# A change to a kernel

A Trainium2 kernel in raw Bass. Each change is traced through the code before it is run; then its result is given, and at the end why.

## The inputs

The reference program's inputs, by name, type and shape:

~~~text
x: float32 [64, 32, 512]
cond_128: float32 [64, 128]
fside_S_0: float32 [32]
L0_cond_W0: float32 [128, 128]
L0_cond_b0: float32 [128]
L0_cond_W1: float32 [128, 128]
L0_cond_b1: float32 [128]
L0_cond_W2: float32 [128, 8]
L0_cond_b2: float32 [8]
L0_cond_weight: float32 [8, 32, 32, 1]
L0_cond_bias_k: float32 [8, 32]
L0_ffn_W_gate: float16 [1792, 512]
L0_ffn_W_up: float16 [1792, 512]
L0_ffn_W_down: float16 [512, 1792]
L1_cond_weight: float32 [32, 8, 9]
L1_cond_c_weight: float32 [32, 128]
L1_ffn_W_base: float32 [512, 512]
L1_ffn_b_base: float32 [512]
L1_ffn_W_router: float32 [8, 512]
L1_ffn_A_stack: float32 [8, 16, 512]
L1_ffn_B_stack: float32 [8, 512, 16]
L2_cond_W0: float32 [128, 128]
L2_cond_b0: float32 [128]
L2_cond_W1: float32 [128, 128]
L2_cond_b1: float32 [128]
L2_cond_W2: float32 [128, 8]
L2_cond_b2: float32 [8]
L2_cond_weight: float32 [8, 32, 32, 1]
L2_cond_bias_k: float32 [8, 32]
L2_ffn_router_weight: float32 [64, 512]
L2_ffn_router_bias: float32 [64]
L2_ffn_expert_bias: float32 [64, 512]
L3_cond_W0: float32 [128, 128]
L3_cond_b0: float32 [128]
L3_cond_W1: float32 [128, 128]
L3_cond_b1: float32 [128]
L3_cond_W2: float32 [128, 8]
L3_cond_b2: float32 [8]
L3_cond_weight: float32 [8, 32, 32, 1]
L3_cond_bias_k: float32 [8, 32]
L3_ffn_weight: float32 [512, 512]
L3_ffn_bias: float32 [512]
L3_ffn_gate_w: float32 [8, 512]
L3_ffn_in_channel_scale: float32 [8, 512]
L3_ffn_out_channel_scale: float32 [8, 512]
~~~

## The kernel

This version passes the check below. Parts that the changes do not touch are left out, as marked.

~~~python
from contextlib import ExitStack
import concourse.bass as bass
from concourse import mybir
F32 = mybir.dt.float32
F32R = mybir.dt.float32r
ALU = mybir.AluOpType
ACT = mybir.ActivationFunctionType
AX = mybir.AxisListType.X
P = 128
D = 512
S = D // P
ROWS = 32
NB = 64
TB = P // ROWS
NT = NB // TB
GT = 4
G = NT // GT
GB = GT * TB
TOK = GT * P
K = 8
# ... lines 21 to 26 left out
E2 = 64
LOWEST = -3.0e38
E3 = 8
NPAD = 96
TAPS, PAD = 9, 4
CB = 3
ds = bass.ds
def build(nc, A, out):
    ctx = ExitStack()
    with ctx:
        def sb(name, shape, dt=F32):
            return ctx.enter_context(nc.sbuf_tensor(name, shape, dt))
        def sem(name):
            return ctx.enter_context(nc.semaphore(name))
# ... lines 41 to 46 left out
        x_all = sb("x_all", [P, NT, D])
        xs = sb("xs", [P, GT, D])
        cT = sb("cT", [P, S, TOK])
        c_hi = sb("c_hi", [P, S, TOK], F32R)
        c_lo = sb("c_lo", [P, S, TOK], F32R)
        with ExitStack() as first:
            def sb0(name, dt):
                return first.enter_context(nc.sbuf_tensor(name, [P, 2, TOK], dt))
            silu, hff, h_hi, h_lo = sb0("silu", F32), sb0("hff", F32), sb0("h_hi", F32R), sb0("h_lo", F32R)
        c_hi_odd = sb("c_hi_odd", [P, S, TOK], F32R)
        c_lo_odd = sb("c_lo_odd", [P, S, TOK], F32R)
        agg = sb("agg", [P, 3, NT, ROWS])
        prod = sb("prod", [P, GT, K, ROWS])
        blk = sb("blk", [P, GT, P])
        bias_bc = sb("bias_bc", [P, TOK])
# ... lines 62 to 65 left out
        pack_b = sb("pack_b", [NB, 3 * K + P + NT * K + ROWS])
        b2, selrep, jmask, fside = views(pack_b, 3 * K, P, NT * K, ROWS)
        pack_c = sb("pack_c", [P, 3 * K * ROWS + 3 * ROWS + TB + P + ROWS])
        wk, kbias, bmask, ident, cwT = views(pack_c, 3 * K * ROWS, 3 * ROWS, TB, P, ROWS)
# ... lines 70 to 76 left out
        btab = sb("btab", [NB, 4, ROWS])
# ... lines 78 to 82 left out
        stat = sb("stat", [P, 4, GT])
# ... lines 84 to 86 left out
            wl0 = first.enter_context(nc.sbuf_tensor("wl0", [P, M, 2 * S * P + D], F32R))
        lg = sb("lg", [P, GT, E2])
        ex = sb("ex", [P, GT, E2])
        rest = sb("rest", [P, GT, E2])
        logit = sb("logit", [P, GT, E2])
        war = sb("war", [P, S, AR])
        wbase = sb("wbase", [P, S, D])
        wlb = sb("wlb", [P, D])
        bbase = sb("bbase", [P, D])
        hm = sb("hm", [P, GT, P])
# ... lines 97 to 103 stand in the diff
        inc3 = sb("inc3", [P, D])
        outc3 = sb("outc3", [P, D])
        t1 = sb("t1", [P, GT, D])
        osc = sb("osc", [P, GT, D])
        wcat = sb("wcat", [P, GT, P])
        rcat = sb("rcat", [P, GT, P])
        eb_hi = sb("eb_hi", [P, D], F32R)
        eb_lo = sb("eb_lo", [P, D], F32R)
        sgn = sb("sgn", [P, S, D], F32R)
# ... lines 113 to 124 stand in the diff
        s_pack_b = sem("s_pack_b")
        s_pack_c = sem("s_pack_c")
        s_pack_d = sem("s_pack_d")
        s_x = sem("s_x")
# ... lines 129 to 131 left out
        s_weights23 = sem("s_weights23")
# ... lines 133 to 144 left out
        s_mix0 = sem("s_mix0")
        s_blk_half = sem("s_blk_half")
        s_bias_mm = sem("s_bias_mm")
        s_btab = sem("s_btab")
# ... lines 149 to 156 stand in the diff
        s_product = [sem(f"s_product{i}") for i in range(4)]
        s_x_new = [sem(f"s_x_new{i}") for i in range(4)]
        s_c_hi = sem("s_c_hi")
        s_c_lo_even = sem("s_c_lo_even")
# ... lines 161 to 166 left out
        s_h_lo = sem("s_h_lo")
# ... lines 168 to 170 left out
        s_hm = sem("s_hm")
        s_hm_turned = sem("s_hm_turned")
        s_hmT = sem("s_hmT")
        s_base_bias = sem("s_base_bias")
# ... lines 175 to 189 stand in the diff
        s_rcat = sem("s_rcat")
        s_rcat_turned = sem("s_rcat_turned")
        s_wT3 = sem("s_wT3")
        s_in_scale = sem("s_in_scale")
# ... lines 194 to 198 left out
        s_scaled_lo_odd = sem("s_scaled_lo_odd")
        s_bias3 = sem("s_bias3")
        s_rescaled = sem("s_rescaled")
        s_tail = sem("s_tail")
# ... lines 203 to 209 stand in the diff
        def _(sp):
            xd = A["x"].rearrange("(j p) n -> p j n", p=P)
            od = out.rearrange("(j p) n -> p j n", p=P)
            sp.dma_start(pack_a[:], A["pack_a"]).then_inc(s_pack_a, 16)
            sp.dma_start(pack_d[:], A["pack_d"]).then_inc(s_pack_d, 16)
# ... lines 215 to 225 stand in the diff
                    sp.wait_ge(s_cond_mm[1], g * GT)
                for s in range(S):
                    for b in range(TB):
# ... lines 229 to 239 stand in the diff
            sp.wait_ge(s_slice[M - 1], 16)
            sp.dma_start(x_all[:], xd).then_inc(s_x, 16)
            sp.dma_start(wconv[:], A["wconv"]).then_inc(s_wconv, 16)
            for g in range(1, G):
                bias(0, g)
                sp.wait_ge(s_cond_mm[0], g * S)
                sp.dma_start(xs[:], xd[:, g * GT:(g + 1) * GT, :]).then_inc(s_staged[0], 16)
                if g == 1:
                    sp.wait_ge(s_pad, 1)
                    regroup(0)
            bias(1, 0)
            sp.wait_ge(s_up, G * M)
# ... lines 252 to 264 stand in the diff
            for g in range(G):
                for j in range(g * GT, (g + 1) * GT):
                    sp.wait_ge(s_x_new[3], j + 1)
                    if j == NT - 1:
                        sp.wait_ge(s_tail, 1)
                    sp.dma_start(od[:, j, :], x_all[:, j, :]).then_inc(s_out, 16)
            sp.wait_ge(s_out, 16 * NT)
        @block.gpsimd
        def _(pool):
            pool.memset(stg[:, :, 0:P + 2:P + 1], 0.0).then_inc(s_pad, 1)
            def weights(m0, m1):
                for m in range(m0, m1):
                    pool.dma_start(wl0[:, m, :], A["wl0"][m]).then_inc(s_slice[m], 16)
# ... lines 278 to 282 left out
            def mix(i, q):
                a = att_bc[:, i, q * GT * K:(q + 1) * GT * K].rearrange("p (j k) -> p j k", k=K)
                step(pool.tensor_tensor(prod[:], a.unsqueeze(3).broadcast_to([P, GT, K, ROWS]),
                                        wk[:, i].unsqueeze(1).broadcast_to([P, GT, K, ROWS]), ALU.mult))
                for n in (4, 2):
                    step(pool.tensor_tensor(prod[:, :, 0:n], prod[:, :, 0:n], prod[:, :, n:2 * n], ALU.add))
                step(pool.tensor_tensor(agg[:, i, q * GT:(q + 1) * GT], prod[:, :, 0], prod[:, :, 1], ALU.add))
            def split_c(g):
                for s in (0, 2):
                    pool.wait_ge(s_c_hi, S * g + s + 1)
                    pool.tensor_tensor(c_lo[:, s], cT[:, s], c_hi[:, s].bitcast(F32), ALU.subtract).then_inc(s_c_lo_even, 1)
            def block_diagonal(l, g):
                if not isinstance(g, int) or g > 0:
                    pool.wait_ge(s_cond_mm[l], g * S)
                elif l > 0:
                    pool.wait_ge(s_cond_mm[{2: 0, 3: 2}[l]], G * S)
                pool.tensor_tensor(blk[:].rearrange("p j (b o) -> p j b o", b=TB),
                                   agg[:, COND[l], ds(g * GT, GT)].unsqueeze(2).broadcast_to([P, GT, TB, ROWS]),
                                   bmask.unsqueeze(1).unsqueeze(3).broadcast_to([P, GT, TB, ROWS]),
                                   ALU.mult).then_inc(s_blk[l], 1)
# ... lines 303 to 306 left out
            pool.tensor_tensor(terms.rearrange("p (b o) -> p b o", o=ROWS),
                               attT[:, 0, 0:GB].unsqueeze(2).broadcast_to([P, GB, ROWS]),
                               kbias[:, 0:ROWS].unsqueeze(1).broadcast_to([P, GB, ROWS]), ALU.mult).then_inc(s_terms, 1)
# ... lines 310 to 317 left out
            with pool.Fori(1, G) as g:
                block_diagonal(0, g)
                split_c(g)
            block_diagonal(2, 0)
            def base_bias(g):
                pool.wait_ge(s_weights1, 64)
                pool.wait_ge(s_staged[1], STG * (g + 1))
                xg = x_all[:, ds(g * GT, GT), :]
# ... lines 326 to 332 stand in the diff
            pool.tensor_tensor(eb_lo[:], eb2[:], eb_hi[:].bitcast(F32), ALU.subtract).then_inc(s_w_lo, 1)
            pool.wait_ge(s_w_lo, 1)
            for n, (w, src) in enumerate(((in_w, inc3), (out_w, outc3))):
                pool.tensor_tensor(w[half:P], src[half:P], w[half:P].bitcast(F32), ALU.subtract).then_inc(s_w_lo, 1)
                pool.wait_ge(s_w_lo, n + 2)
# ... lines 338 to 353 stand in the diff
                    pool.wait_ge(s_scaled_hi, S * g + s + 1)
                    pool.tensor_tensor(lo[:, s], cT[:, s], hi[:, s].bitcast(F32), ALU.subtract).then_inc(s_scaled_lo_even, 1)
            def bias_3(g):
                pool.wait_ge(s_cond_mm[3], S * (g + 1))
                xg = x_all[:, g * GT:(g + 1) * GT, :]
                pool.tensor_tensor(xg, xg, bias3[:].unsqueeze(1).broadcast_to([P, GT, D]), ALU.add).then_inc(s_bias3, 1)
            def finish_3(g, js):
                pool.wait_ge(s_bias3, g + 1)
                for j in js:
                    pool.wait_ge(s_rescaled, g * GT + j + 1)
                    xg = x_all[:, g * GT + j, :]
                    pool.tensor_tensor(xg, xg, t1[:, j], ALU.add).then_inc(s_x_new[3], 1)
            block_diagonal(3, 1)
            split_x(0)
            bias_3(0)
            for g in range(G - 1):
                if g + 2 < G:
                    block_diagonal(3, g + 2)
# ... lines 372 to 377 left out
            pool.tensor_tensor(x_all[:, NT - 1, 0:D // 2], x_all[:, NT - 1, 0:D // 2], t1[:, GT - 1, 0:D // 2],
                               ALU.add).then_inc(s_x_new[3], 1)
        @block.tensor
        def _(pe):
            def mm(o, l, r, start=True, stop=True):
                return pe.matmul(o, l, r, start=start, stop=stop)
            def cols(j):
                return slice(j * P, (j + 1) * P)
            pe.wait_ge(s_pack_a, 16)
            for i in range(3):
                mm(bank(i)[:, 0:NB], net_w0[:, i * HID:(i + 1) * HID], condT).then_inc(s_mlp, 1)
            pe.wait_ge(s_pack_d, 16)
            for i in range(3):
                pe.wait_ge(s_gelu, i + 1)
                mm(bank(3 + i)[:, 0:NB], net_w1[:, i * HID:(i + 1) * HID], h1[:, i]).then_inc(s_mlp, 1)
            for i in range(3):
                pe.wait_ge(s_gelu, 3 + i + 1)
                mm(bank(6)[0:NB, i * K:(i + 1) * K], h2[:, i], net_w2[:, i * K:(i + 1) * K]).then_inc(s_mlp, 1)
            pe.wait_ge(s_set, 2)
            for n in range(5):
                mm(bank(7)[:, 0:P], ones[:], ones[:])
            pe.wait_ge(s_att, 7)
            mm(bank(3)[:, 0:NT * K], selrep, att_m[:, 0]).then_inc(s_att_spread, 1)
            pe.wait_ge(s_pack_c, 16)
            pe.transpose(bank(0)[:, 0:NB], att_m[:, 0], ident[0:NB, 0:NB]).then_inc(s_att_turned, 1)
            pe.wait_ge(s_att, 9)
            mm(bank(2)[:, 0:2 * NT * K], selrep, att_m[:, 1:3].rearrange("b i n -> b (i n)")).then_inc(s_att_spread, 1)
            for i in (1, 2):
                ins = pe.transpose(bank(1)[:, (i - 1) * NB:i * NB], att_m[:, i], ident[0:NB, 0:NB])
            ins.then_inc(s_att_turned, 1)
            pe.wait_ge(s_terms, 1)
            mm(bank(0), ones[:], terms).then_inc(s_bias0, 1)
            def nothing():
# ... lines 411 to 422 stand in the diff
                for s, b in enumerate(banks):
                    before[s]()
                    cond_chunk(l, g, s, b)
            def gate_up(g, m):
# ... lines 427 to 431 left out
                for u, done in ((0, s_gate), (1, s_up)):
# ... lines 433 to 436 left out
                    for c, s in passes:
# ... lines 438 to 441 left out
                        first, last = s == 0 and c is c_hi, s == S - 1 and c is c_lo
                        ins = mm(bank(b + u), wl0[:, m, cols(u * S + s)], c[:, s], first, last)
                    ins.then_inc(done, 1)
            def down(g, m):
                pe.wait_ge(s_h_lo, g * M + m + 1)
                w = wl0[:, m, 2 * S * P:2 * S * P + D]
                for j in range(GT):
                    mm(bank(j), h_hi[:, m % 2, cols(j)], w, start=m == 0, stop=False)
                    ins = mm(bank(j), h_lo[:, m % 2, cols(j)], w, start=False, stop=m == M - 1)
                    if m == M - 1:
                        ins.then_inc(s_product[0], 1)
            def conv(g, j):
                if j == 0:
                    pe.wait_ge(s_staged[1], STG * (g + 1))
                for b in range(TB):
                    for c in range(CB):
                        ins = mm(bank(4 + j)[:, cols(b)], stg[:, j * TB + b, c:c + P], wconv[:, c],
                                 start=c == 0, stop=c == CB - 1)
                ins.then_inc(s_cond_mm[1], 1)
            def layer0(g, more):
# ... lines 462 to 466 left out
                if more:
                    cond(0, g + 1, UPPER, [nothing, nothing, lambda: pe.wait_ge(s_h, g * M + M), nothing])
# ... lines 469 to 475 left out
            pe.wait_ge(s_staged[0], 16)
            for ready, js in ((s_blk_half, (0, 1)), (s_blk[0], (2, 3))):
                pe.wait_ge(ready, 1)
                for s in range(S):
                    for j in js:
                        ins = mm(bank(4 + s)[:, cols(j)], xs[:, j, cols(s)], blk[:, j])
                    if 3 in js:
                        ins.then_inc(s_cond_mm[0], 1)
            pe.wait_ge(s_attT, 2)
            for l, i in COND.items():
                mm(bank(1)[0:NB, l * ROWS:(l + 1) * ROWS], attT[:, i], kbias[:, i * ROWS:(i + 1) * ROWS])
            mm(bank(1)[0:NB, ROWS:2 * ROWS], condT, cwT).then_inc(s_bias_mm, 1)
            with pe.Fori(0, G - 1) as g:
                layer0(g, True)
            layer0(G - 1, False)
            def lora_a_router(g):
                pe.wait_ge(s_weights1, 64)
                pe.wait_ge(s_cT[1], GT * g + GT)
                for j in range(GT):
                    for s in range(S):
                        ins = mm(bank(4 + j)[:, 0:AR], cT[:, s, cols(j)], war[:, s], s == 0, s == S - 1)
                ins.then_inc(s_lora_a, 1)
            def base(g):
                for j in range(GT):
                    for s in range(S):
                        mm(bank(j), cT[:, s, cols(j)], wbase[:, s], s == 0, False)
            def turn_hm(g):
                for j in range(GT):
                    ins = pe.transpose(bank(4)[:, cols(j)], hm[:, j], ident)
                ins.then_inc(s_hm_turned, 1)
            def lora_b(g):
                pe.wait_ge(s_hmT, g + 1)
                for j in range(GT):
                    mm(bank(j), hmT[:, cols(j)], wlb[:], False, True).then_inc(s_product[1], 1)
            def layer1(g, more):
                base(g)
                pe.wait_ge(s_hm, g + 1)
                if more:
                    for j in range(GT - 1):
                        conv(g + 1, j)
                    pe.wait_ge(s_cT[1], GT * (g + 1) + 1)
                    turn_hm(g)
                    conv(g + 1, GT - 1)
                    lora_b(g)
                    lora_a_router(g + 1)
                else:
# ... lines 522 to 560 stand in the diff
                    for s in range(S):
                        ins = mm(bank(4)[:, j * P:j * P + NPAD], cT[:, s, cols(j)], wr3[:, s], s == 0, s == S - 1)
                ins.then_inc(s_router3, 1)
            def sign_product(g, j, chunks=range(S)):
                hi, lo = halves(g)
                if chunks[0] == 0:
                    pe.wait_ge(s_osc, GT * g + j + 1)
                passes = [(part, s) for s in chunks for part in (hi, lo)]
                if j == 0:
                    passes = [(part, s) for part in (hi, lo) for s in chunks]
                for part, s in passes:
# ... lines 572 to 575 left out
                    first, last = s == 0 and part is hi, s == S - 1 and part is lo
                    ins = mm(bank(j), part[:, s, cols(j)], sgn[:, s], first, last)
                if last:
                    ins.then_inc(s_product[3], 1)
            def turn_routing(g):
                pe.wait_ge(s_rcat, g + 1)
                for j in range(GT):
                    ins = pe.transpose(bank(5)[:, cols(j)], rcat[:, j], ident)
# ... lines 584 to 595 stand in the diff
            def cond3(g):
                cond(3, g, UPPER, [(lambda s=s: pe.wait_ge(s_scaled, S * (g - 1) + s + 1)) for s in range(S)])
            lora_a_router(0)
            pe.wait_ge(s_x_new[0], G * GT)
# ... lines 600 to 609 stand in the diff
            turn_routing(0)
            in_scales(0)
            out_scales(0, (0, 1))
            for s in LATE:
# ... lines 614 to 631 left out
        def _(act):
            def copy(o, i):
                return act.activation(o, i, ACT.Copy)
            act.dma_start(pack_b[:], A["pack_b"]).then_inc(s_pack_b, 16)
# ... lines 636 to 638 left out
            for n, dst in enumerate((h1, h2)):
                for i in range(3):
                    at = 3 * n + i
                    act.wait_ge(s_mlp, at + 1)
                    act.activation(dst[:, i], bank(at)[:, 0:NB], ACT.Gelu, bias=net_b[:, at:at + 1]).then_inc(s_gelu, 1)
# ... lines 644 to 651 left out
            copy(bias_bc[:], bank(0)).then_inc(s_bias_bc[0], 16)
# ... lines 653 to 655 left out
            def split_c(g):
                for s in range(S):
                    act.wait_ge(s_cT[0], S * g + s + 1)
                    copy(c_hi[:, s], cT[:, s]).then_inc(s_c_hi, 1)
            def layer0(g, more):
# ... lines 661 to 666 left out
                if more:
                    split_c(g + 1)
            split_c(0)
            act.wait_ge(s_bias_mm, 1)
            copy(btab[:].rearrange("b l o -> b (l o)"), bank(1)[0:NB, 0:4 * ROWS]).then_inc(s_btab, 1)
# ... lines 672 to 678 stand in the diff
            act.activation(sgn[:], wsg[:], ACT.Sign).then_inc(s_w_hi, 1)
            def exp(s_ready, s_done, g, width):
                act.wait_ge(s_ready, g + 1)
                act.activation(ex[:, :, 0:width], lg[:, :, 0:width], ACT.Exp).then_inc(s_done, 1)
            with act.Fori(0, G) as g:
# ... lines 684 to 706 stand in the diff
                copy(wT[:], bank(5)).then_inc(s_wT3, 1)
                def high(n):
                    act.wait_ge(s_scaled, S * g + n + 1)
                    copy(halves(g)[0][:, n], cT[:, n]).then_inc(s_scaled_hi, 1)
# ... lines 711 to 721 left out
        def _(dve):
            def tt(o, a, b, op):
                return dve.tensor_tensor(o, a, b, op)
# ... lines 725 to 729 left out
            tt(flat, bank(6)[0:NB, 0:3 * K], b2, ALU.add).then_inc(s_att, 1)
            dve.wait_ge(s_att, 1)
            dve.tensor_reduce(st0[:, 0], att[:], AX, ALU.max).then_inc(s_att, 1)
            dve.wait_ge(s_att, 2)
            tt(att[:], att[:], st0[:, 0].unsqueeze(2).broadcast_to([NB, 3, K]), ALU.subtract).then_inc(s_att, 1)
            dve.wait_ge(s_aexp, 1)
            dve.tensor_reduce(st0[:, 0], att[:], AX, ALU.add).then_inc(s_att, 1)
            dve.wait_ge(s_att, 4)
            dve.reciprocal(st0[:, 1], st0[:, 0]).then_inc(s_att, 1)
            dve.wait_ge(s_att, 5)
            tt(att[:], att[:], st0[:, 1].unsqueeze(2).broadcast_to([NB, 3, K]), ALU.mult).then_inc(s_att, 1)
            dve.wait_ge(s_att, 6)
            for i in range(3):
                tt(att_m[:, i].rearrange("b (j k) -> b j k", k=K), jmask.rearrange("b (j k) -> b j k", k=K),
                   att[:, i].unsqueeze(1).broadcast_to([NB, NT, K]), ALU.mult).then_inc(s_att, 1)
            dve.wait_ge(s_pack_c, 16)
            dve.wait_ge(s_att_spread, 1)
            for n in range(2):
                js = slice(n * GT // 2, (n + 1) * GT // 2)
                a = bank(3)[:, 0:GT * K].rearrange("p (j k) -> p j k", k=K)[:, js]
                half = [P, GT // 2, K, ROWS]
                tt(prod0[:, js], a.unsqueeze(3).broadcast_to(half), wk[:, 0].unsqueeze(1).broadcast_to(half),
                   ALU.mult).then_inc(s_mix0, 1)
                dve.wait_ge(s_mix0, 2 * n + 1)
                dve.tensor_reduce(agg[:, 0, js], prod0[:, js].rearrange("p j k o -> p j o k"), AX, ALU.add).then_inc(s_mix0, 1)
                dve.wait_ge(s_mix0, 2 * n + 2)
# ... lines 756 to 766 stand in the diff
                for j in range(GT):
                    dve.wait_ge(s_cond_mm[1], GT * g + j + 1)
                    o = cT[:, :, j * P:(j + 1) * P].rearrange("p s (b o) -> p b s o", o=ROWS)
                    tt(o, bank(4 + j).rearrange("p (b s o) -> p b s o", b=TB, s=S),
                       v[:, j * TB:(j + 1) * TB].unsqueeze(2).broadcast_to([P, TB, S, ROWS]), ALU.add).then_inc(s_cT[1], 1)
            def residual(l, g):
                for j in range(GT):
                    dve.wait_ge(s_product[l], GT * g + j + 1)
                    xt = x_all[:, ds(g * GT + j, 1), :]
                    tt(xt, xt, bank(j).unsqueeze(1), ALU.add).then_inc(s_x_new[l], 1)
            def split_c(g):
                for s in (1, 3):
                    dve.wait_ge(s_c_hi, S * g + s + 1)
                    tt(c_lo[:, s], cT[:, s], c_hi[:, s].bitcast(F32), ALU.subtract).then_inc(s_c_lo_odd, 1)
            def layer0(g, more):
                for m in range(M):
# ... lines 783 to 785 left out
                    tt(hff[:, m % 2], silu[:, m % 2], bank(5 + 2 * (m % 2)), ALU.mult).then_inc(s_h, 1)
                    dve.wait_ge(s_h_hi, n + 1)
                    tt(h_lo[:, m % 2], hff[:, m % 2], h_hi[:, m % 2].bitcast(F32), ALU.subtract).then_inc(s_h_lo, 1)
                if more:
                    cond(0, g + 1, UPPER)
# ... lines 791 to 795 left out
            cond(0, 0, UPPER)
            split_c(0)
            dve.wait_ge(s_btab, 1)
            tt(btab[:, 1], btab[:, 1], fside, ALU.add).then_inc(s_btab, 1)
            with dve.Fori(0, G - 1) as g:
                layer0(g, True)
            layer0(G - 1, False)
            def bc(v, n):
                return v.unsqueeze(2).broadcast_to([P, GT, n])
            def alone():
                dve.memset(scrap[:], 0.0)
            def linker(base, per, g):
                n = [0]
                def link(ins, apart=False):
                    n[0] += 1
                    ins.then_inc(s_dve_step, 1)
                    dve.wait_ge(s_dve_step, base + per * g + n[0])
                    if apart:
# ... lines 814 to 820 stand in the diff
                link = linker(0, PER1, g)
                e, c = ex[:, :, 0:E1], lg[:, :, 0:E1]
                head = ps[:, 4:8, E1 * RANK:AR]
                dve.wait_ge(s_lora_a, g + 1)
                link(dve.tensor_reduce(stat[:, 0], head, AX, ALU.max))
                tt(c, head, bc(stat[:, 0], E1), ALU.subtract).then_inc(s_shifted1, 1)
                dve.wait_ge(s_exp1, g + 1)
                alone()
                for j in range(GT):
                    ins = dve.max(m8[:, j], ex[:, j, 0:E1])
                link(ins)
                link(dve.tensor_copy(t8[:, :, 0:TOP1], m8[:, :, 0:TOP1]), True)
                for j in range(GT):
                    ins = dve.match_replace(rest[:, j, 0:E1], t8[:, j], ex[:, j, 0:E1], 0.0)
                link(ins)
                link(tt(stat[:, 1], m8[:, :, 0], m8[:, :, 1], ALU.add))
                link(tt(c, e, rest[:, :, 0:E1], ALU.subtract))
                link(dve.reciprocal(stat[:, 2], stat[:, 1]))
                link(dve.tensor_scalar(stat[:, 2], stat[:, 2], LORA_SCALE, None, ALU.mult))
                link(tt(c, c, bc(stat[:, 2], E1), ALU.mult))
                assert link.count[0] == PER1
                h = ps[:, 4:8, 0:E1 * RANK].rearrange("p j (e r) -> p j e r", r=RANK)
                tt(hm[:].rearrange("p j (e r) -> p j e r", r=RANK), h,
                   c.unsqueeze(3).broadcast_to([P, GT, E1, RANK]), ALU.mult).then_inc(s_hm, 1)
            dve.memset(t8[:], -1.0).then_inc(s_set, 1)
            dve.wait_ge(s_set, 3)
            with dve.Fori(0, G - 1) as g:
# ... lines 848 to 851 left out
            route1(G - 1)
            cond(2, 0, SPARING)
            dve.wait_ge(s_base_bias, G)
# ... lines 855 to 863 stand in the diff
                tt(lg[:], logit[:], bc(m8[:, :, 0], E2), ALU.subtract).then_inc(s_shifted2, 1)
# ... lines 865 to 895 stand in the diff
                lt = bank(4).rearrange("p (j e) -> p j e", j=GT)[:, :, 0:E3]
                e = ex[:, :, 0:E3]
                link(dve.tensor_reduce(stat[:, 0], lt, AX, ALU.max))
                tt(lg[:, :, 0:E3], lt, bc(stat[:, 0], E3), ALU.subtract).then_inc(s_shifted3, 1)
                dve.wait_ge(s_exp3, g + 1)
                link(dve.tensor_reduce(stat[:, 1], e, AX, ALU.add))
                link(dve.reciprocal(stat[:, 2], stat[:, 1]))
                link(tt(e, e, bc(stat[:, 2], E3), ALU.mult))
                r4 = rcat[:].rearrange("p j (q k) -> p j q k", q=4)
                for q in (0, 2):
                    ins = dve.tensor_copy(r4[:, :, q, 0:E3].bitcast(F32R), e)
                link(ins)
                link(tt(r4[:, :, 1, 0:E3], e, r4[:, :, 0, 0:E3], ALU.subtract))
                assert link.count[0] == PER3
                tt(r4[:, :, 3, 0:E3], e, r4[:, :, 0, 0:E3], ALU.subtract).then_inc(s_rcat, 1)
            def scale_in(g, chunks):
                for s in chunks:
                    dve.wait_ge(s_in_scale, S * g + s + 1)
                    tt(cT[:, s], cT[:, s], bank(4 + s if g else IN_BANKS0[s]), ALU.mult).then_inc(s_scaled, 1)
            def split_x(g, s):
                hi, lo = halves(g)
                dve.wait_ge(s_scaled_hi, S * g + s + 1)
                tt(lo[:, s], cT[:, s], hi[:, s].bitcast(F32), ALU.subtract).then_inc(s_scaled_lo_odd, 1)
            def scale_out(g, js):
                for j in js:
                    dve.wait_ge(s_product[3], GT * g + j + 1)
                    if g:
# ... lines 923 to 934 stand in the diff
                route3(g)
                if g:
                    scale_out(g - 1, range(1, GT - 1))
# ... lines 938 to 950 left out
            tt(x_all[:, NT - 1, D // 2:D], x_all[:, NT - 1, D // 2:D], t1[:, GT - 1, D // 2:D], ALU.add).then_inc(s_tail, 1)
def kernel(**inputs):
# ... lines 953 to 956 left out
    def cols(a):
        return a.reshape(*a.shape[:-1], P, S).swapaxes(-1, -2).reshape(a.shape)
    def rows(a):
        return a.reshape(P, S, a.shape[-1])
    def everywhere(a):
        return np.broadcast_to(a, (P, *a.shape))
# ... lines 963 to 969 left out
    b2 = np.broadcast_to(np.concatenate([v[c + "b2"] for c in conds]), (NB, 3 * K))
    wk = np.stack([np.tile(v[c + "weight"][..., 0].transpose(2, 0, 1), (TB, 1, 1)) for c in conds], 1)
    kbias = np.stack([np.tile(v[c + "bias_k"], (NT, 1)) for c in conds], 1)
    bmask = np.repeat(np.eye(TB, dtype=np.float32), ROWS, 0)
    selrep = np.zeros((NB, TB, ROWS), np.float32)
# ... lines 975 to 978 left out
    wconv = np.zeros((S, ROWS, CB, S, ROWS), np.float32)
    ig = cw.shape[1]
    for r in range(S):
        for tap in range(TAPS):
            at = r + tap - PAD + S
            for o in range(ROWS):
# ... lines 985 to 992 left out
    dn = cols(np.ascontiguousarray(v["L0_ffn_W_down"].T)).reshape(M, P, D)
# ... lines 994 to 996 left out
    host = {
        "x": cols(v["x"].reshape(NB * ROWS, D)),
        "pack_a": beside(v["cond_128"].T, *nets("W0"), *nets("b0"), *nets("b1")),
        "pack_d": beside(*nets("W1"), *nets("W2")),
        "pack_b": beside(b2, selrep, jmask, np.broadcast_to(v["fside_S_0"], (NB, ROWS))),
        "pack_c": beside(wk, kbias, bmask, np.eye(P, dtype=np.float32), v["L1_cond_c_weight"].T),
        "bbase": everywhere(cols(v["L1_ffn_b_base"])), "wl0": np.concatenate([gu, dn], 2),
        "wconv": wconv.reshape(P, CB, P), "wbase": cols(rows(v["L1_ffn_W_base"].T)), "war": rows(a_r.T),
        "wlb": cols(v["L1_ffn_B_stack"].transpose(0, 2, 1).reshape(E1 * RANK, D)),
        "wr2": padded(rows(v["L2_ffn_router_weight"].T), NPAD), "rb2": everywhere(v["L2_ffn_router_bias"]),
        "eb2": np.tile(cols(v["L2_ffn_expert_bias"]), (2, 1)),
        "wr3": padded(rows(v["L3_ffn_gate_w"].T), NPAD),
# ... lines 1009 to 1022 left out
~~~

## The check

Each version is built for the chip and then run in the instruction-level simulator with its race detector on. The run must end, and the outputs must be finite and agree with the reference within bounds. A version can fail by a data race, a semaphore race, a deadlock, NaN or inf, wrong values, a read of memory that it has not written, or a refusal by the build. The simulator fills memory that was never written with NaN and refuses most reads of bytes that still belong to an earlier tile. The race detector takes semaphore waits and drains, with what follows from them, as order. Queue order serves between TensorE's matmuls and transposes, except in the row-tile case below; on another engine it does not order a compute instruction's write after an earlier compute instruction's read, whatever the distance. It also counts as data races, when nothing orders them, two engines on one PSUM bank and 32-partition quadrant, reads included; two matmuls from different row tiles of one tiling mode into one bank and quadrant; and two Pool instructions in which different Q7 cores both read or both write the same 16 partitions, the cores being counted from each operand's start partition. A wait on an engine's compute instruction covers its earlier compute instructions. Most reads of SBUF or PSUM bytes last written under another tensor's name are refused, padding included.

## Change 1, to the kernel above

~~~diff
--- before.py
+++ after.py
@@ -97,7 +97,6 @@
         hmT = sb("hmT", [P, TOK])
         wr2 = sb("wr2", [P, S, NPAD])
         wr3 = sb("wr3", [P, S, NPAD])
-        rb2 = sb("rb2", [P, E2])
         eb2 = sb("eb2", [P, D])
         wsg = sb("wsg", [P, S, D])
         bias3 = sb("bias3", [P, D])
@@ -113,12 +112,24 @@
         in_w = sb("in_w", [P, D], F32R)
         out_w = sb("out_w", [P, D], F32R)
         wT = sb("wT", [P, TOK], F32R)
+        bias_odd = sb("bias_odd", [P, TOK])
+        lgT2 = sb("lgT2", [P, 2 * P])
+        rbT = sb("rbT", [P, 1])
+        tsum = sb("tsum", [P, 2, GT])
         bias_dram = nc.dram_tensor("bias_dram", (NB, 4, ROWS), F32).ap()
         ps = ctx.enter_context(nc.psum_tensor("ps", [P, 8, 512], F32))
         def bank(i):
             return ps[:, i, :]
         def halves(g):
             return (c_hi_odd, c_lo_odd) if g % 2 else (c_hi, c_lo)
+        def cT2(g):
+            return xs if g % 2 else cT
+        def bias_of(l, g):
+            return bias_odd if l >= 2 and g % 2 else bias_bc
+        def bias_sem(l, g):
+            if l < 2:
+                return s_bias_bc[l], 16 * (g + 1)
+            return (s_bias_odd if g % 2 else s_bias_even)[l], 16 * (g // 2 + 1)
         terms = silu[:, 0]
         prod0 = hff[:].rearrange("p b (j k o) -> p (b j) k o", k=K, o=ROWS)
         s_pack_a = sem("s_pack_a")
@@ -149,8 +160,10 @@
         s_bias_dram = sem("s_bias_dram")
         s_dve_step = sem("s_dve_step")
         s_pool_step = sem("s_pool_step")
-        s_staged = [sem(f"s_staged{i}") for i in range(4)]
-        s_bias_bc = [sem(f"s_bias_bc{i}") for i in range(4)]
+        s_staged = [sem(f"s_staged{i}") for i in range(2)]
+        s_bias_bc = [sem(f"s_bias_bc{i}") for i in range(2)]
+        s_bias_even = {l: sem(f"s_bias_even{l}") for l in (2, 3)}
+        s_bias_odd = {l: sem(f"s_bias_odd{l}") for l in (2, 3)}
         s_blk = [sem(f"s_blk{i}") for i in range(4)]
         s_cond_mm = [sem(f"s_cond_mm{i}") for i in range(4)]
         s_cT = [sem(f"s_cT{i}") for i in range(4)]
@@ -175,15 +188,16 @@
         s_w_hi = sem("s_w_hi")
         s_w_lo = sem("s_w_lo")
         s_router2 = sem("s_router2")
+        s_lgT2 = sem("s_lgT2")
+        s_logits2 = sem("s_logits2")
         s_shifted2 = sem("s_shifted2")
         s_exp2 = sem("s_exp2")
         s_wcat = sem("s_wcat")
         s_share = sem("s_share")
         s_wcat_turned = sem("s_wcat_turned")
         s_wT2 = sem("s_wT2")
-        s_c_back = sem("s_c_back")
         s_t1 = sem("s_t1")
-        s_t1_added = sem("s_t1_added")
+        s_x_pool2 = sem("s_x_pool2")
         s_router3 = sem("s_router3")
         s_shifted3 = sem("s_shifted3")
         s_exp3 = sem("s_exp3")
@@ -203,7 +217,9 @@
         s_out = sem("s_out")
         block = ctx.enter_context(nc.Block())
         COND = {0: 0, 2: 1, 3: 2}
+        DVE2, POOLED = (0, 1), (2, 3)
         UPPER, SPARING = [4, 5, 6, 7], [5, 6, 7, 5]
+        LOADS23 = 16 * 9
         IN_BANKS0, EARLY, LATE = [4, 5, 2, 3], (2, 3), (0, 1)
         STG = 16 * S * TB
         @block.sync
@@ -215,11 +231,19 @@
             sp.dma_start(pack_c[:], A["pack_c"]).then_inc(s_pack_c, 16)
             sp.dma_start(xs[:], xd[:, 0:GT, :]).then_inc(s_staged[0], 16)
             def bias(l, g):
-                if l > 0 or g > 0:
+                if l >= 2:
+                    if g == 0 and l == 2:
+                        sp.wait_ge(s_cT[1], G * S)
+                    elif l == 3 and g < 2:
+                        sp.wait_ge(s_cT[2], (G - 1 + g) * S)
+                    elif g >= 2:
+                        sp.wait_ge(s_cT[l], (g - 1) * S)
+                elif l > 0 or g > 0:
                     before, done = (l, g * S) if g else (l - 1, G * S)
                     sp.wait_ge(s_cT[before], done)
                 src = bias_dram[g * GB:(g + 1) * GB, l, :].unsqueeze(0).broadcast_to([P, GB, ROWS])
-                sp.dma_start(bias_bc[:].rearrange("p (b o) -> p b o", o=ROWS), src).then_inc(s_bias_bc[l], 16)
+                dst = bias_of(l, g)
+                sp.dma_start(dst[:].rearrange("p (b o) -> p b o", o=ROWS), src).then_inc(bias_sem(l, g)[0], 16)
             def regroup(g):
                 sp.wait_ge(s_x_new[0], (g + 1) * GT)
                 if g:
@@ -229,11 +253,6 @@
                         src = x_all[b * ROWS:(b + 1) * ROWS, g * GT:(g + 1) * GT, s * P:(s + 1) * P]
                         dst = stg[s * ROWS:(s + 1) * ROWS, b:GB:TB, 1:P + 1]
                         sp.dma_start(dst, src).then_inc(s_staged[1], 16)
-            def stage(g):
-                before, done = (2, g * S) if g else (0, G * S)
-                sp.wait_ge(s_cond_mm[before], done)
-                sp.wait_ge(s_x_new[1], (g + 1) * GT)
-                sp.dma_start(xs[:], x_all[:, g * GT:(g + 1) * GT, :]).then_inc(s_staged[2], 16)
             sp.wait_ge(s_btab, 2)
             sp.dma_start(bias_dram, btab[:]).then_inc(s_bias_dram, 16)
             sp.wait_ge(s_bias_dram, 16)
@@ -252,13 +271,14 @@
             for dst, src in ((war, "war"), (wbase, "wbase"), (bbase, "bbase"), (wlb, "wlb")):
                 sp.dma_start(dst[:], A[src]).then_inc(s_weights1, 16)
             for dst, src in ((eb2, "eb2"), (inc3, "inc3"), (outc3, "outc3"), (wsg, "wsg"),
-                             (wr2, "wr2"), (rb2, "rb2"), (wr3, "wr3"), (bias3, "bias3")):
+                             (wr2, "wr2"), (wr3, "wr3"), (bias3, "bias3")):
                 sp.dma_start(dst[:], A[src]).then_inc(s_weights23, 16)
+            for h in range(2):
+                sp.dma_start(rbT[h * E2:(h + 1) * E2], A["rb2"][0:1, :].rearrange("o e -> e o")).then_inc(s_weights23, 16)
             for g in range(1, G):
                 regroup(g)
                 bias(1, g)
             for g in range(G):
-                stage(g)
                 bias(2, g)
             for g in range(G):
                 bias(3, g)
@@ -326,7 +346,7 @@
                 pool.tensor_tensor(xg, xg, bbase[:].unsqueeze(1).broadcast_to([P, GT, D]),
                                    ALU.add).then_inc(s_base_bias, 1)
             base_bias(0)
-            pool.wait_ge(s_weights23, 16 * 8)
+            pool.wait_ge(s_weights23, LOADS23)
             pool.wait_ge(s_w_hi, 4)
             half = P // 2
             pool.wait_ge(s_base_bias, 1)
@@ -338,16 +358,16 @@
             with pool.Fori(1, G) as g:
                 base_bias(g)
             def add_scaled(g):
-                pool.wait_ge(s_staged[2], (g + 1) * 16)
-                for j in range(GT):
-                    pool.wait_ge(s_t1, g * GT + j + 1)
-                    xg = x_all[:, ds(g * GT + j, 1), :]
-                    pool.tensor_tensor(xg, xg, t1[:, j:j + 1, :], ALU.add).then_inc(s_t1_added, 1)
-            with pool.Fori(1, G) as g:
-                block_diagonal(2, g)
-                add_scaled(g - 1)
-            block_diagonal(3, 0)
-            add_scaled(G - 1)
+                for n, j in enumerate(POOLED):
+                    pool.wait_ge(s_t1, g * len(POOLED) + n + 1)
+                    xg = x_all[:, g * GT + j, :]
+                    pool.tensor_tensor(xg, xg, t1[:, j], ALU.add).then_inc(s_x_pool2, 1)
+            for g in range(G):
+                if g + 1 < G:
+                    block_diagonal(2, g + 1)
+                else:
+                    block_diagonal(3, 0)
+                add_scaled(g)
             def split_x(g):
                 hi, lo = halves(g)
                 for s in (0, 2):
@@ -411,12 +431,17 @@
                 pass
             def cond_chunk(l, g, s, b):
                 for j in range(GT):
-                    x = x_all[:, g * GT + j, cols(s)] if l == 3 else xs[:, j, cols(s)]
+                    x = x_all[:, g * GT + j, cols(s)] if l >= 2 else xs[:, j, cols(s)]
                     ins = mm(bank(b)[:, cols(j)], x, blk[:, j])
                 ins.then_inc(s_cond_mm[l], 1)
+            def x2_ready(g):
+                pe.wait_ge(s_x_new[2], len(DVE2) * (g + 1))
+                pe.wait_ge(s_x_pool2, len(POOLED) * (g + 1))
             def cond(l, g, banks, before):
                 if l == 3:
-                    pe.wait_ge(s_x_new[2], GT * (g + 1))
+                    x2_ready(g)
+                elif l == 2:
+                    pe.wait_ge(s_x_new[1], GT * (g + 1))
                 else:
                     pe.wait_ge(s_staged[l], 16 * (g + 1))
                 pe.wait_ge(s_blk[l], g + 1)
@@ -522,39 +547,51 @@
                     cond(2, 0, SPARING, [nothing, nothing, nothing, lambda: (turn_hm(g), pe.wait_ge(s_cT[2], 1))])
                     lora_b(g)
                     pe.wait_ge(s_w_lo, 3)
-                    pe.wait_ge(s_weights23, 16 * 8)
+                    pe.wait_ge(s_weights23, LOADS23)
                     router2(0)
                 pe.wait_ge(s_x_new[1], GT * (g + 1))
             def router2(g):
                 pe.wait_ge(s_cT[2], S * (g + 1))
-                for j in range(GT):
-                    for s in range(S):
-                        ins = mm(bank(4)[:, j * P:j * P + NPAD], cT[:, s, cols(j)], wr2[:, s], s == 0, s == S - 1)
+                for s in range(S):
+                    c = cT2(g)[:, s].rearrange("p (a h n) -> p h a n", a=2, h=2)
+                    for h in range(2):
+                        ins = mm(bank(4)[h * E2:(h + 1) * E2, 0:2 * P], wr2[:, s, 0:E2], c[:, h], s == 0, s == S - 1)
                 ins.then_inc(s_router2, 1)
+            def turn_logits2(g):
+                pe.wait_ge(s_lgT2, g + 1)
+                for a in range(2):
+                    ins = pe.transpose(bank(4)[:, (2 + a) * P:(3 + a) * P], lgT2[:, cols(a)], ident)
+                ins.then_inc(s_logits2, 1)
             def turn_weights(g):
                 pe.wait_ge(s_wcat, g + 1)
                 for j in range(GT):
                     ins = pe.transpose(bank(4)[:, cols(j)], wcat[:, j], ident)
                 ins.then_inc(s_wcat_turned, 1)
-            def layer2(g, more):
-                for j in range(GT):
+            def c_back(g, js):
+                for j in js:
+                    if g and j in DVE2:
+                        pe.wait_ge(s_x_new[2], len(DVE2) * (g - 1) + DVE2.index(j) + 1)
+                    elif g:
+                        pe.wait_ge(s_t1, len(POOLED) * (g - 1) + POOLED.index(j) + 1)
                     for s in range(S):
-                        ins = pe.transpose(bank(j)[:, cols(s)], cT[:, s, cols(j)], ident)
-                    ins.then_inc(s_c_back, 1)
-                l, h = (2, g + 1) if more else (3, 0)
-                cond(l, h, SPARING, [nothing, nothing, nothing,
-                                      lambda: (turn_weights(g), pe.wait_ge(s_cT[l], S * h + 1))])
+                        pe.matmul(bank(j)[:, cols(s)], cT2(g)[:, s, cols(j)], ident, start=s == 0, stop=False,
+                                  is_transpose=True)
+            def layer2(g):
+                l, h = (2, g + 1) if g + 1 < G else (3, 0)
+                cond(l, h, SPARING, [nothing, lambda: turn_logits2(g), nothing,
+                                     lambda: pe.wait_ge(s_cT[l], S * h + 1)])
+                c_back(g, DVE2)
+                turn_weights(g)
+                c_back(g, POOLED)
                 pe.wait_ge(s_wT2, g + 1)
                 for j in range(GT):
-                    pe.wait_ge(s_t1, GT * g + j + 1)
-                    mm(bank(j), wT[:, cols(j)], eb_hi[:], True, False)
+                    mm(bank(j), wT[:, cols(j)], eb_hi[:], False, False)
                     mm(bank(j), wT[:, cols(j)], eb_lo[:], False, True).then_inc(s_product[2], 1)
-                if more:
+                if g + 1 < G:
                     router2(g + 1)
                 else:
                     pe.wait_ge(s_w_hi, 4)
                     router3(0)
-                pe.wait_ge(s_x_new[2], GT * (g + 1))
             def router3(g):
                 pe.wait_ge(s_cT[3], S * (g + 1))
                 for j in range(GT):
@@ -584,12 +621,16 @@
                 ins.then_inc(s_rcat_turned, 1)
             def in_scales(g):
                 pe.wait_ge(s_wT3, g + 1)
+                if g == 0:
+                    pe.wait_ge(s_t1, len(POOLED) * G)
                 for s in range(S):
                     mm(bank(4 + s if g else IN_BANKS0[s]), in_w[:, cols(s)], wT[:]).then_inc(s_in_scale, 1)
             def out_scales(g, js=range(GT)):
                 for j in js:
                     if g == 0 and j in IN_BANKS0:
                         pe.wait_ge(s_scaled, IN_BANKS0.index(j) + 1)
+                    elif g == 0:
+                        pe.wait_ge(s_x_new[2], len(DVE2) * G)
                     if g:
                         pe.wait_ge(s_rescaled, GT * (g - 1) + j + 1)
                     mm(bank(j), wT[:, cols(j)], out_w[:]).then_inc(s_out_scale, 1)
@@ -600,10 +641,9 @@
             with pe.Fori(0, G - 1) as g:
                 layer1(g, True)
             layer1(G - 1, False)
-            with pe.Fori(0, G - 1) as g:
-                layer2(g, True)
-            layer2(G - 1, False)
-            pe.wait_ge(s_x_new[2], 2 * GT)
+            for g in range(G):
+                layer2(g)
+            x2_ready(1)
             pe.wait_ge(s_blk[3], 2)
             for s in EARLY:
                 cond_chunk(3, 1, s, 4 + s)
@@ -672,7 +712,7 @@
             with act.Fori(0, G - 1) as g:
                 layer0(g, True)
             layer0(G - 1, False)
-            act.wait_ge(s_weights23, 16 * 8)
+            act.wait_ge(s_weights23, LOADS23)
             act.wait_ge(s_product[0], G * GT)
             for dst, src in ((eb_hi, eb2), (in_w, inc3), (out_w, outc3)):
                 copy(dst[:], src[:]).then_inc(s_w_hi, 1)
@@ -684,23 +724,20 @@
                 exp(s_shifted1, s_exp1, g, E1)
                 act.wait_ge(s_hm_turned, g + 1)
                 copy(hmT[:], bank(4)).then_inc(s_hmT, 1)
-            def scaled(g, j):
-                act.wait_ge(s_c_back, GT * g + j + 1)
-                act.activation(t1[:, j], bank(j), ACT.Copy, scale=stat[:, 3, j:j + 1]).then_inc(s_t1, 1)
-            def layer2(g, more):
+            def layer2(g):
+                act.wait_ge(s_router2, g + 1)
+                act.activation(lgT2[:], bank(4)[:, 0:2 * P], ACT.Identity, bias=rbT[:]).then_inc(s_lgT2, 1)
                 exp(s_shifted2, s_exp2, g, E2)
-                act.wait_ge(s_share, g + 1)
-                scaled(g, 0)
-                scaled(g, 1)
                 act.wait_ge(s_wcat_turned, g + 1)
                 copy(wT[:], bank(4)).then_inc(s_wT2, 1)
-                scaled(g, 2)
-                scaled(g, 3)
-                if more:
-                    act.wait_ge(s_t1_added, GT * (g + 1))
-            with act.Fori(0, G - 1) as g:
-                layer2(g, True)
-            layer2(G - 1, False)
+                act.wait_ge(s_share, g + 1)
+                if g:
+                    act.wait_ge(s_x_pool2, len(POOLED) * g)
+                for j in POOLED:
+                    act.wait_ge(s_product[2], GT * g + j + 1)
+                    act.activation(t1[:, j], bank(j), ACT.Copy, scale=stat[:, 3, j:j + 1]).then_inc(s_t1, 1)
+            for g in range(G):
+                layer2(g)
             for g in range(G):
                 exp(s_shifted3, s_exp3, g, E3)
                 act.wait_ge(s_rcat_turned, g + 1)
@@ -756,11 +793,13 @@
                 half = [P, GT // 2, TB, ROWS]
                 tt(blk[:, js].rearrange("p j (b o) -> p j b o", b=TB), agg[:, 0, js].unsqueeze(2).broadcast_to(half),
                    bmask.unsqueeze(1).unsqueeze(3).broadcast_to(half), ALU.mult).then_inc(s_blk_half if n == 0 else s_blk[0], 1)
-            def cond(l, g, banks):
-                dve.wait_ge(s_bias_bc[l], 16 * (g + 1))
-                for s in range(S):
+            def cond(l, g, banks, chunks=range(S)):
+                dst = cT2(g) if l == 2 else cT
+                if chunks[0] == 0:
+                    dve.wait_ge(*bias_sem(l, g))
+                for s in chunks:
                     dve.wait_ge(s_cond_mm[l], S * g + s + 1)
-                    tt(cT[:, s], bank(banks[s]), bias_bc[:], ALU.add).then_inc(s_cT[l], 1)
+                    tt(dst[:, s], bank(banks[s]), bias_of(l, g)[:], ALU.add).then_inc(s_cT[l], 1)
             def cond1(g):
                 dve.wait_ge(s_bias_bc[1], 16 * (g + 1))
                 v = bias_bc[:].rearrange("p (b o) -> p b o", o=ROWS)
@@ -814,7 +853,7 @@
                         alone()
                 link.count = n
                 return link
-            PER1, PER2, PER3 = 9, 6, 6
+            PER1, PER2, PER3 = 9, 8, 6
             base2 = PER1 * G
             base3 = base2 + PER2 * G
             def route1(g):
@@ -855,9 +894,9 @@
             residual(1, G - 1)
             def route2(g):
                 link = linker(base2, PER2, g)
-                dve.wait_ge(s_router2, g + 1)
-                lt = bank(4).rearrange("p (j e) -> p j e", j=GT)[:, :, 0:E2]
-                link(tt(logit[:], lt, rb2[:].unsqueeze(1).broadcast_to([P, GT, E2]), ALU.add), True)
+                lt = bank(4)[:, 2 * P:4 * P].rearrange("p (j e) -> p j e", j=GT)
+                dve.wait_ge(s_logits2, g + 1)
+                link(dve.tensor_copy(logit[:], lt), True)
                 for j in range(GT):
                     ins = dve.max(m8[:, j], logit[:, j])
                 link(ins)
@@ -865,31 +904,37 @@
                 for j in range(GT):
                     ins = dve.match_replace(rest[:, j], m8[:, j], logit[:, j], LOWEST)
                 link(ins)
-                link(tt(rest[:], rest[:], logit[:], ALU.not_equal))
                 dve.wait_ge(s_exp2, g + 1)
-                dve.tensor_reduce(stat[:, 1], ex[:], AX, ALU.add)
-                link(tt(lg[:], ex[:], rest[:], ALU.mult))
-                dve.reciprocal(stat[:, 2], stat[:, 1])
-                dve.tensor_reduce(stat[:, 0], lg[:], AX, ALU.add)
-                link(dve.tensor_copy(wcat[:, :, 0:E2].bitcast(F32R), lg[:]))
-                tt(stat[:, 3], stat[:, 0], stat[:, 2], ALU.mult).then_inc(s_share, 1)
-                tt(wcat[:, :, E2:2 * E2], lg[:], wcat[:, :, 0:E2], ALU.subtract).then_inc(s_wcat, 1)
+                for j in range(GT):
+                    ins = dve.scalar_tensor_tensor(lg[:, j], rest[:, j], LOWEST, ex[:, j], ALU.is_equal, ALU.mult,
+                                                   accum_out=tsum[:, 0, j:j + 1])
+                link(ins)
+                link(dve.reciprocal(stat[:, 0], tsum[:, 0]))
+                link(tt(wcat[:, :, 0:E2].bitcast(F32R), lg[:], bc(stat[:, 0], E2), ALU.mult))
+                for j in range(GT):
+                    ins = dve.scalar_tensor_tensor(wcat[:, j, E2:2 * E2], lg[:, j], stat[:, 0, j:j + 1], wcat[:, j, 0:E2],
+                                                   ALU.mult, ALU.subtract)
+                ins.then_inc(s_wcat, 1)
+                link(dve.tensor_reduce(tsum[:, 1], ex[:], AX, ALU.add))
+                link(dve.reciprocal(stat[:, 1], tsum[:, 1]))
+                tt(stat[:, 3], tsum[:, 0], stat[:, 1], ALU.mult).then_inc(s_share, 1)
+                dve.wait_ge(s_share, g + 1)
                 assert link.count[0] == PER2
             def final2(g):
-                for j in range(GT):
+                for n, j in enumerate(DVE2):
                     dve.wait_ge(s_product[2], GT * g + j + 1)
-                    dve.wait_ge(s_t1_added, GT * g + j + 1)
-                    xt = x_all[:, ds(g * GT + j, 1), :]
-                    dve.scalar_tensor_tensor(xt, bank(j).unsqueeze(1), stat[:, 2, j:j + 1], xt, ALU.mult,
+                    xt = x_all[:, g * GT + j, :]
+                    dve.scalar_tensor_tensor(xt, bank(j), stat[:, 3, j:j + 1], xt, ALU.mult,
                                              ALU.add).then_inc(s_x_new[2], 1)
-            with dve.Fori(0, G - 1) as g:
+            for g in range(G):
+                last = g + 1 == G
+                l, h = (3, 0) if last else (2, g + 1)
+                cond(l, h, SPARING, (0,))
                 route2(g)
-                cond(2, g + 1, SPARING)
+                if last:
+                    dve.memset(rcat[:], 0.0)
+                cond(l, h, SPARING, (1, 2, 3))
                 final2(g)
-            route2(G - 1)
-            dve.memset(rcat[:], 0.0)
-            cond(3, 0, SPARING)
-            final2(G - 1)
             def route3(g):
                 link = linker(base3, PER3, g)
                 dve.wait_ge(s_router3, g + 1)
@@ -923,12 +968,13 @@
                         dve.wait_ge(s_x_new[3], GT * (g - 1) + j + 1)
                     tt(t1[:, j], osc[:, j], bank(j), ALU.mult).then_inc(s_rescaled, 1)
             def cond3(g, chunks):
-                dve.wait_ge(s_bias_bc[3], 16 * (g + 1))
+                dve.wait_ge(*bias_sem(3, g))
                 for s in chunks:
                     n = (EARLY + LATE).index(s) if g == 1 else s
                     dve.wait_ge(s_cond_mm[3], S * g + n + 1)
                     dve.wait_ge(s_scaled_lo_odd if s % 2 else s_scaled_lo_even, 2 * (g - 1) + s // 2 + 1)
-                    tt(cT[:, s], bank(4 + s), bias_bc[:], ALU.add).then_inc(s_cT[3], 1)
+                    tt(cT[:, s], bank(4 + s), bias_of(3, g)[:], ALU.add).then_inc(s_cT[3], 1)
+            dve.wait_ge(s_x_pool2, len(POOLED) * G)
             for g in range(G):
                 if g:
                     scale_out(g - 1, range(1))
~~~

### Trace

1. Hunks in order.
- `rb2` goes. `bias_odd`, `lgT2`, `rbT`, `tsum` are added, with `cT2` (odd groups in `xs`), `bias_of` and `bias_sem`.
- Semaphores: staged and bias lists shrink; even/odd bias, `s_lgT2`, `s_logits2`, `s_x_pool2` are added; `s_c_back` and `s_t1_added` go.
- sync: new `bias` waits, `stage` removed, two `rbT` loads.
- Pool: adds only j=2,3.
- PE: layer 2 condition reads `x_all`; `router2` is turned round; `turn_logits2` is added; `c_back` opens the accumulation in banks 0-3; new waits in `in_scales` and `out_scales`.
- ScalarE: `lgT2`, then scaling of j=2,3.
- DVE: split `cond`, new `route2`, `final2` for j=0,1, `PER2` 8, and a final wait on `s_x_pool2`.

2. Load count. The tuples give 7 loads and `rbT` gives 2, so 9, and `LOADS23 = 16 * 9` is the full total at every waiter. `rbT[h*64:(h+1)*64]` is [64, 1] from a [1, 64] row turned round; both halves are written. ScalarE waits `s_weights23` at 144 before layer 2.

3. Bias buffers. (2,0) fills `bias_bc` after `s_cT[1]` 16, past the last `cond1`. (2,1) is the first write of `bias_odd`. (2,2) waits `s_cT[2]` 4 and (2,3) waits 8. (3,0) waits 12, when cond(2,2) has read `bias_bc`; (3,1) waits 16. (3,2) and (3,3) wait `s_cT[3]` 4 and 8. Can two DMAs share one semaphore in flight? (2,2) needs cond(2,0), which waited for 16 of `s_bias_even[2]`. No. In `Fori` calls l is below 2, so `g % 2` is never evaluated.

4. Does `xs` carry stale readers? cond(2,1) on DVE writes it after `s_cond_mm[2]` 5, and that PE instruction follows all layer 0 matmuls. cond(2,2) rewrites `cT` after a matmul in layer2(1), behind layer2(0)'s `c_back`. At the last trip cond(3,0) writes `cT` while layer2(3) reads `xs`. Separate buffers.

5. `x_all` in place of the staged copy. cond(2,g) waits `s_x_new[1]` at 4(g+1), which is the residual. The later writers of group g, `final2` and the Pool add, wait on `s_product[2]` directly or through `s_t1`; those matmuls follow the read. For layer 3, `x2_ready(g)` asks both counts at 2(g+1).

6. `router2` shapes. c[:, h] is [128, 2, 128], tokens j=2a+h; output is 64 partitions by 256 columns, at partition 0 or 64. Interleaved starts in one bank: does h=1 clear h=0? The Trainium skill's PSUM page puts the zero region at the quadrants written, 0-1 against 2-3, so no. Both use the same rows of the array. `lgT2` row h*64+e plus `rbT` gives the right bias. Transposes land at column 256+128a+64h+e = 256+64j+e, which is exactly what `lt` reads. The output view is flat while the moving view is 2 by 128; element counts agree at 256. Whether the builder wants equal view ranks is not shown.

7. Bank 4 accesses. ScalarE reads before `s_lgT2`, PE transposes after it. DVE copies after `s_logits2`; `turn_weights` waits `s_wcat`, after that copy. `router2(g+1)` follows `s_wT2`. Bank 5 reuse in chunk 3 waits `s_cT[l]` at S*h+1, which DVE supplies before `route2`.

8. `c_back`. s=0 starts and clears the bank's bits; s=1..3 write other columns with clear bits, overwriting and setting them. The exception about transposes not setting bits is for 1- or 2-byte outputs; the PSUM page states that an fp32 one sets them. Then `mm(bank(j), ..., eb_hi[:], False, False)` adds. Data as stationary and identity as moving is the right order for `in.T @ identity`.

9. Reuse of banks 0-3. For g=1, j=0 waits `s_x_new[2]` 1 and j=2 waits `s_t1` 1; at g=3 the values are 5 and 5. Group 0 follows the wait on `s_x_new[1]` 16. Layer 3: `in_scales(0)` waits `s_t1` 8 for banks 2,3, and `out_scales` for j=0,1 waits `s_x_new[2]` 8.

10. `route2` links: copy, max, match_replace, masked sum, reciprocal, high part, sum, reciprocal, making 8 = `PER2`. The low part carries `s_wcat`, and the next link covers it. `stat[:, 3]` is read after `dve.wait_ge(s_share, g + 1)`. Is its rewrite ordered after ScalarE's scale read? DVE first waits `s_exp2` g+1, behind those activations. `tsum[:, 0]` is rewritten after the same share wait. `wcat` is rewritten after `s_logits2`, issued behind `turn_weights(g-1)`.

11. Values. The old result was c*share plus (lg@eb)/sum(ex). The new one is (c + (lg/t)@eb)*t/sum(ex), the same. `rest == LOWEST` marks the eight replaced logits. The sum in `accum_out` must be an addition; the printed code does not say, but the use only makes sense so.

12. `t1`. ScalarE waits `s_x_pool2` 2g before rewriting; Pool waits `s_t1` 2g+n+1. DVE's layer 3 write waits `s_x_pool2` 8. `rcat` is memset before `route3`, with links between.

13. Cycle check, g=0: DVE chunk 0 needs PE cond(2,1), which needs `s_blk[2]` 2; Pool gives it after `s_cond_mm[2]` 4. PE then needs `s_lgT2`, `s_wcat`, `s_wT2`, each from work already free to run. At g=3, block_diagonal(3,0) needs `s_cond_mm[2]` 16, reached in layer2(2). No ring appears.

14. The tensors declared after `wl0` grow by 2048+1024+4+32-256, about 2.8 KiB per partition. The total cannot be formed, since M and several tensors are left out. Dropping `rb2` shifts later tensors down 256 bytes over old `wl0` space; the load waits are unchanged and `rbT` lies far up the list.

15. Weighing: no ordering gap or miscount turned up. The riskiest new access is the accumulation onto fp32 transposes in banks 0-3, closed by `start=s == 0` together with the waits in `c_back`. Residual risk lies in builder rules for `is_transpose`, view ranks and space. The forecast is a pass.

Verdict before the run: it passes the check (chance of passing: 77 in 100).

### Result

The version failed with a data race.

~~~text
RaceCondition: Single-core race (core 0)
READ(wl0) without proper synchronization with prior op WRITE(rbT) that updates s_weights23 to 128, but this READ only waited on s_weights23 >= 0. The prior op is SDMA packets on HWDGE queue of SP (qSPDynamicHW) engines 0,1,2,3,4,5,6,7,8,9,10,11,12,13,14,15 (#41 on engine 0).
Prior Instruction I-106 :  SP DMACopy out=[dt.float32@rbT_set:[[1, 64], [1, 1]]] in=[dt.float32@in_rb2_set:[[1, 64], [1, 1]]] queue=qSPDynamicHW mode=Copy oob_is_err=True cce_op=AluOpType.bypass single_packet=False ant_dge_precooked=False  update:S[s_weights23]+=16
Current Instruction I-1433 :  PE Matmult wait:S[s_h_lo]>=56 out=[dt.float32@ps_set:[[4096, 128], [1, 512]]] in=[dt.float32r@wl0_set+20992:[[21504, 128], [1, 512]], dt.float32r@h_hi_set+512:[[1024, 128], [1, 128]]] start_tensor_calc=False stop_tensor_calc=False tile_size=(128, 128) tile_position=(0, 0) 
~~~

## Trying a fix

The first `rbT` load, which raises `s_weights23` from 7 * 16 = 112 to 128, writes bytes that a PE matmul still reads as `wl0`. That read starts at 20992 = 13 * 1536 + 1024 with row 21504: the `down` part of m = 13, under `s_h_lo` >= 56, hence g = 3. SP waited only for `s_up` at G * M, which the gate and up matmuls raise before `down(3, 13)`. The seven other loads end far lower in the row; the change declares `rbT` behind `lgT2`, likely about element 21024. Its second load has the same fault. With `rbT` left where it lies, a repair must order both after the last `down`. `s_product[0]` at G * GT does that wherever `rbT` lies; moving the declaration would rest on left-out sizes.

~~~diff
--- before.py
+++ after.py
@@ -274,4 +274,5 @@
                              (wr2, "wr2"), (wr3, "wr3"), (bias3, "bias3")):
                 sp.dma_start(dst[:], A[src]).then_inc(s_weights23, 16)
+            sp.wait_ge(s_product[0], G * GT)
             for h in range(2):
                 sp.dma_start(rbT[h * E2:(h + 1) * E2], A["rb2"][0:1, :].rearrange("o e -> e o")).then_inc(s_weights23, 16)
~~~

The sixteenth increment of `s_product[0]` sits on the last layer 0 `down` matmul, so both `rbT` writes follow every `wl0` read. No layer 0 work needs a later SP step, so no ring arises, and `LOADS23` keeps its nine loads. ScalarE's `lgT2` and DVE's `tsum` already come after layer 0, as does `bias_odd`. Space is unchanged. The remaining risk is a second fault in layers 2 and 3 that this race hid. Chance of passing: 77 in 100.

The patched version passed the check.

The run confirms that ordering both `rbT` loads behind `s_product[0]` at 16 removes the reported race and hides no second fault that this check finds; it proves nothing about a chip. The patch cures the fault and keeps the change. The later `regroup` and `bias` steps on SP now wait too. One slip: "which the gate and up matmuls raise" is inexact, since `(1, s_up)` ties it to up alone. Element 21024 and the place given to the seven other loads rest on left-out sizes; the wait does not.

## Why change 1 failed

The deciding rule is the check's demand for waits between engines: a DMA write into reused bytes must be ordered after their last read under the old name. `sp.wait_ge(s_up, G * M)` had been enough before the change most likely because `rb2` and the other loads lay low in the overlay, over slices already read by then; the size `AR` and the loop of PE's `layer0` are left out. On a chip nothing guarantees the order either, and an early write would corrupt a down weight.

The trace in hindsight. Step 14 went wrong. It noted the overlay ("over old `wl0` space") and then closed with "the load waits are unchanged and `rbT` lies far up the list". Being far up the list was the danger: no offsets were added to see which slice lay beneath. Step 15 repeated the miss: it said that no ordering gap had turned up, and it named the accumulation in banks 0-3 as the riskiest new access.

Step 2 counted the new loads and checked that both halves of `rbT` are written, but did not ask who last read those bytes. ScalarE's writes of `eb_hi`, `in_w` and `out_w` stand behind `act.wait_ge(s_product[0], G * GT)`, a hint that late overlay space needs the later wait. The patched version puts the same wait on SP ahead of the `rbT` loads.

To carry over. When a DMA-loaded tensor is added or moved in space laid over a closed scope, compute its byte offset, find the last reader of those bytes under the old name, and check that the load's own wait covers that reader.
